# A change to a kernel

A Trainium2 kernel in raw Bass. Each change is traced through the code before it is run; then its result is given, and at the end why.

## The kernel

This version passes the check below. Parts that the changes do not touch are left out, as marked.

~~~python
from contextlib import ExitStack
import concourse.bass as bass
from concourse import mybir
ALU = mybir.AluOpType
ACT = mybir.ActivationFunctionType
F32 = mybir.dt.float32
F32R = mybir.dt.float32r
AX_X = mybir.AxisListType.X
P = 128
EPS = 1e-5
PATCH, STRIDE = 16, 8
HEADS = 8
TOPK = 42
TAKEN = -2.0
def audio_tower(nc, x, tok_W, tok_b, w_qkv, w_out, b_out, w1, b1, w2, b2, router_w, router_b, out):
    B, T, D = x.shape
    E, _, H = w1.shape
    N = out.shape[1]
    M = N + 1
    HD = D // HEADS
    SCALE = float(HD) ** -0.5
    PAIRS = B // 2
    PN, PM = 2 * N, 2 * M
    TOK = B * N
    GP = 4
# ... lines 26 to 31 stand in the diff
    NB = len(blocks)
    NG = NB // 2
    chunks = [(blocks[2 * c][0], blocks[2 * c][1] + blocks[2 * c + 1][1]) for c in range(NG)]
    HALVES = 2 * E
    DROP = E - TOPK
    ROUNDS = -(-DROP // 8)
    LASTDROP = DROP - 8 * (ROUNDS - 1)
    comb_dram = nc.dram_tensor("comb_scratch", (E, TOK), F32).ap()
    with ExitStack() as ctx:
        def sb(name, shape, dt=F32):
            return ctx.enter_context(nc.sbuf_tensor(name, shape, dt))
        def sem(name):
            return ctx.enter_context(nc.semaphore(name))
        ps = ctx.enter_context(nc.psum_tensor("ps", [P, 8, BLK], F32))
        ident = sb("ident", [P, P])
        ones_mean = sb("ones_mean", [P, P])
        ones_row = sb("ones_row", [1, P])
# ... lines 49 to 52 left out
        W_raw = sb("W_raw", [P, D * PATCH])
# ... lines 54 to 56 left out
        rw_sb = sb("rw_sb", [P, E])
        rb_sb = sb("rb_sb", [1, E])
        b1_raw = sb("b1_raw", [P, P])
        b1T = sb("b1T", [P, HALVES])
        b2_sb = sb("b2_sb", [E, D])
        b1_col = sb("b1_col", [P, 4, 1])
        zeros2 = sb("zeros2", [P, 4])
        pool_tick = sb("pool_tick", [P, 1])
        hT = sb("hT", [P, TOK])
        xn = sb("xn", [P, TOK])[:, :]
# ... lines 67 to 72 stand in the diff
        parts_hi = sb("parts_hi", [P, 2 * SLOT], F32R)
        parts_lo = sb("parts_lo", [P, 2 * SLOT], F32R)
        g_hi = parts_hi[:, 0:2 * TOK].rearrange("p (s n) -> p s n", s=2)
        g_lo = parts_lo[:, 0:2 * TOK].rearrange("p (s n) -> p s n", s=2)
        x_hi = sb("x_hi", [P, TOK], F32R)
        x_lo = sb("x_lo", [P, TOK], F32R)
        w_raw = sb("w_raw", [P, 2, 2 * H])
        w_hi = sb("w_hi", [P, 2, 2 * H], F32R)
        w_lo = sb("w_lo", [P, 2, 2 * H], F32R)
        gflat = gbuf[:, :, :].rearrange("p a b -> p (a b)")
        cflat = cbuf[:, :, :].rearrange("p a b -> p (a b)")
        xin = gflat[:, 0:GP * STRIDE * D].rearrange("p (a b) -> p a b", a=GP)
        XTN = STRIDE * GP * PM
        xT_hi = parts_hi[:, 0:2 * XTN].rearrange("p (s r a m) -> p s r a m", s=2, r=STRIDE, a=GP)
        xT_lo = parts_lo[:, 0:2 * XTN].rearrange("p (s r a m) -> p s r a m", s=2, r=STRIDE, a=GP)
        WT_hi = x_hi[:, 0:PATCH * P].rearrange("p (f e) -> p f e", f=PATCH)
        WT_lo = x_lo[:, 0:PATCH * P].rearrange("p (f e) -> p f e", f=PATCH)
        xc, sq, diag = (cflat[:, k * GN:(k + 1) * GN] for k in range(3))
        at = [0]
# ... lines 92 to 99 stand in the diff
        pT = carve(8 * P).rearrange("p (s c n) -> p s c n", s=2, c=4)
        assert at[0] <= 2 * TOK
        o_st = gflat[:, 0:2 * PN].rearrange("p (s n) -> p s n", s=2)
# ... lines 103 to 114 stand in the diff
        s_const = sem("s_const")
        s_bias = sem("s_bias")
        s_small = sem("s_small")
        s_wraw = sem("s_wraw")
        s_wt = sem("s_wt")
        s_wt_hi = sem("s_wt_hi")
        s_wt_lo = sem("s_wt_lo")
        s_xzero = sem("s_xzero")
        s_xin = [sem(f"s_xin{p}") for p in range(GP)]
        s_xt = sem("s_xt")
        s_xt_hi = sem("s_xt_hi")
        s_xt_lo = sem("s_xt_lo")
        s_tok = sem("s_tok")
        s_tok_out = sem("s_tok_out")
# ... lines 129 to 135 stand in the diff
        w_loaded = [sem(f"w_loaded{s}") for s in range(2)]
        c_loaded = [sem(f"c_loaded{s}") for s in range(2)]
        c_first = [[sem(f"c_first{e}{c}") for c in range(3)] for e in range(2)]
        s_acc = sem("s_acc")
        w_split = sem("w_split")
        s_tick = sem("s_tick")
        b1_ready = sem("b1_ready")
        w_hi_done = sem("w_hi_done")
        up_done = sem("up_done")
        gelu_done = sem("gelu_done")
        mul_done = sem("mul_done")
        hi_done = sem("hi_done")
        lo_done = sem("lo_done")
        down_done = sem("down_done")
        s_y = sem("s_y")
        s_yt = sem("s_yt")
        s_yst = sem("s_yst")
        s_out = sem("s_out")
# ... lines 154 to 170 stand in the diff
        EX2 = E // 2 - 1
        @block.sync
        def _(sp):
            nc_ = sp
            nc_.dma_start(W_raw[:, :], tok_W).then_inc(s_wraw, 16)
            sp.wait_ge(s_xzero, 1)
            SPLIT = 32
            def frames(g, p):
                pair = g * GP + p
                rows = x[bass.ds(2 * pair, 2), 0:N * STRIDE, :].rearrange("b (m r) d -> m b (r d)", r=STRIDE)
                sp.dma_start(xin[0:2 * SPLIT, p, :], rows[0:SPLIT, :, :]).then_inc(s_xin[p], 16)
                sp.dma_start(xin[2 * SPLIT:PN, p, :], rows[SPLIT:N, :, :]).then_inc(s_xin[p], 16)
                rest = x[bass.ds(2 * pair, 2), N * STRIDE:T, :].rearrange("b r d -> b (r d)")
                sp.dma_start(xin[PN:PM, p, 0:(T - N * STRIDE) * D], rest).then_inc(s_xin[p], 16)
            for p in range(GP):
                frames(0, p)
            small = [(bias_cols[:, 0:1], tok_b.rearrange("(p a) -> p a", a=1)),
                     (bias_cols[:, 1:2], b_out.rearrange("(p a) -> p a", a=1)),
                     (wqkv_sb[:, :], w_qkv), (wout_sb[:, :], w_out), (rw_sb[:, :], router_w),
                     (rb_sb[:, :], router_b.rearrange("(a e) -> a e", a=1)),
# ... lines 191 to 213 stand in the diff
            with sp.Fori(0, EX2) as i:
                for slot in range(2):
                    sp.wait_ge(w_split, 2 * i + slot + 1)
                    weights(2 * i + 2 + slot, slot)
                    sp.wait_ge(mul_done, (2 * i + slot + 1) * 2 * NG)
                    combine(2 * i + 2 + slot, slot)
            rows = out.rearrange("b n d -> (b n) d").rearrange("(t p) d -> p t d", p=P)
            for c, (t0, t1) in enumerate(OUT_TILES):
                sp.wait_ge(s_yst, c + 1)
                sp.dma_start(rows[:, t0:t1, :], y_st[:, t0:t1, :]).then_inc(s_out, 16)
            sp.wait_ge(s_out, 16 * len(OUT_TILES))
        @block.gpsimd
        def _(pool):
# ... lines 227 to 242 left out
            pool.affine_select(out=parity_mask[:, 0, :], in_=parity_mask[:, 0, :], compare_op=ALU.is_ge, fill=0.0,
                               base=N - 1, pattern=[[0, HD]], channel_multiplier=-1).then_inc(s_const, 1)
            pool.affine_select(out=parity_mask[:, 1, :], in_=parity_mask[:, 1, :], compare_op=ALU.is_ge, fill=0.0,
                               base=-N, pattern=[[0, HD]], channel_multiplier=1).then_inc(s_const, 1)
            pool.wait_ge(s_const, 13)
            pool.affine_select(out=head_mask[:, :], in_=head_mask[:, :], compare_op=ALU.is_ge, fill=0.0, base=HD - 1,
                               pattern=[[HD, HEADS]], channel_multiplier=-1).then_inc(s_const, 1)
            pool.wait_ge(s_const, 14)
            def invert(n, a, dg):
                pool.wait_ge(ln["ve"], n + 1)
                pool.tensor_tensor(inv[0:PN, 1, :], inv[0:PN, 0, :], minus_half[0:PN, :], ALU.pow).then_inc(ln["inv"], 1)
                pool.wait_ge(ln["inv"], n + 1)
                pool.tensor_tensor(dg[0:PN, :].rearrange("p (a n) -> p a n", a=GP),
# ... lines 256 to 284 stand in the diff
                if not first:
                    pool.wait_ge(s_tick, e - 1)
                    pool.wait_ge(down_done, (e - 1) * 2 * NG)
                    pool.tensor_tensor(pool_tick[:, :], eps_cols[:, 0:1], eps_cols[:, 0:1], ALU.add).then_inc(s_tick, 1)
                pool.tensor_copy(w_hi[:, slot, :], w_raw[:, slot, :]).then_inc(w_hi_done, 1)
                pool.wait_ge(w_hi_done, e + 1)
                pool.tensor_tensor(w_lo[:, slot, :], w_raw[:, slot, :], w_hi[:, slot, :].bitcast(F32),
# ... lines 292 to 297 stand in the diff
        @block.tensor
        def _(pe):
            pe.wait_ge(s_const, 14)
            pe.wait_ge(s_wraw, 16)
            Wv = W_raw[:, :].rearrange("e (d f) -> e f d", f=PATCH)
            for f in range(PATCH):
                mm = pe.transpose(ps[:, 4 + f // 4, f % 4 * P:(f % 4 + 1) * P], Wv[:, f, :], ident[:, :])
                if f % 4 == 3:
                    mm.then_inc(s_wt, 1)
            def transpose_frames(g, k, first):
# ... lines 308 to 312 left out
                for c in range(4):
                    r = 4 * half + c
                    mm = pe.transpose(ps[:, k % 4, c * PM:(c + 1) * PM], xin[0:PM, p, r * D:(r + 1) * D],
                                      ident[0:PM, 0:PM])
                mm.then_inc(s_xt, 1)
            def embed(g, f, slot):
# ... lines 319 to 324 left out
                mm = pe.matmul(o, WT_hi[:, f, :], hi, start=False, stop=(f == PATCH - 1))
                if f == PATCH - 1:
                    mm.then_inc(s_tok, 1)
            def mean(g, n):
                if not (isinstance(n, int) and n == 0):
                    pe.wait_ge(ln["xn"], n)
                pe.matmul(ps[:, 7, 0:GN], ones_mean[:, :], hT[:, bass.ds(g * GN, GN)],
                          start=True, stop=True).then_inc(ln["mean"], 1)
            def variance(n, squares):
                pe.wait_ge(ln["sq"], n + 1)
                for a in range(GP):
                    mm = pe.matmul(ps[0:PN, 7, GN + 2 * a:GN + 2 * a + 1], squares[:, a * PN:(a + 1) * PN], ones_mean[:, 0:1],
                                   start=True, stop=True)
                mm.then_inc(ln["var"], 1)
            def spread(n, dg):
                pe.wait_ge(ln["diag"], n + 1)
                pe.matmul(ps[:, 7, 0:GN], ones_sq[0:PN, :], dg[0:PN, :], start=True, stop=True).then_inc(ln["wide"], 1)
# ... lines 342 to 357 left out
            pe.wait_ge(s_wt_lo, 4)
            tokens(0, 0, first=True)
            tokens(1, 1)
            tokens(2, 0)
            with pe.Fori(1, GROUPS // 2 - 1) as j:
# ... lines 363 to 374 stand in the diff
                    pe.wait_ge(at_s["k"], i - 1)
                pe.matmul(ps[:, s, 0:PN], wqkv_sb[:, 0:D], tok, start=True, stop=True)
                pe.matmul(ps[:, s, PN:2 * PN], wqkv_sb[:, D:2 * D], tok, start=True, stop=True)
                pe.wait_ge(at_s["xst"], 2 * i + 2)
                for b in range(2):
# ... lines 380 to 385 stand in the diff
                    pe.wait_ge(at_s["sub"], i - 1)
                for b in range(2):
                    mm = pe.matmul(ps[64 * b:64 * b + 64, 2 + s, 0:HEADS * N], q_st[:, s, b, :], k_blk[:, s, b, :, :],
                                   start=True, stop=True)
                mm.then_inc(at_s["s"], 1)
            def flip(i, s4, first):
# ... lines 392 to 394 left out
                for c in range(4):
                    mm = pe.transpose(ps[0:PN, 4, c * P:(c + 1) * P], prob[:, s4, 2 * c:2 * c + 2, :], ident[:, :])
                mm.then_inc(at_s["t"], 1)
            def weigh(i, s, vs, first):
# ... lines 399 to 401 left out
                for c in range(4):
                    for b in range(2):
                        rows = slice(32 * c, 32 * c + 32)
                        mm = pe.matmul(ps[rows, 5, b * N:(b + 1) * N], v_blk[0:PN, vs, b, rows],
                                       pT[0:PN, s, c, 64 * b:64 * b + N], start=True, stop=True)
# ... lines 407 to 420 stand in the diff
                    flip(i - 3, (q - 3) % 4, t == 3)
                if runs(t, 5):
                    project_out(i - 5, (q - 5) % 2, t == 5)
# ... lines 424 to 456 stand in the diff
                if free:
                    pe.wait_ge(gelu_done, k0 + t - 1)
                cols = slice(j * P, (j + 1) * P)
                o = ps[:, 6 + t % 2, 0:n]
                pe.matmul(o, w_hi[:, slot, cols], x_lo[:, s:s + n], start=True, stop=False)
                pe.matmul(o, w_lo[:, slot, cols], x_hi[:, s:s + n], start=False, stop=False)
                pe.matmul(o, w_hi[:, slot, cols], x_hi[:, s:s + n], start=False, stop=True).then_inc(up_done, 1)
            def down(m0, t, w, gs, last=False):
# ... lines 465 to 468 left out
                cols = slice(H + j * P, H + (j + 1) * P)
# ... lines 470 to 472 left out
                mm = pe.matmul(o, w_hi[:, slot, cols], g_hi[:, gs, s:s + n], start=False, stop=last, skip_group_check=True)
                if last:
                    mm.then_inc(s_acc, 1)
                elif t % 2 == 1:
                    mm.then_inc(down_done, 1)
            def step(n, q):
                for t in range(NB):
                    if t == 0 and q % 2 == 0:
                        pe.wait_ge(w_split, (n + 2) // 2 if isinstance(n, int) else n[1])
                    nn = n if isinstance(n, int) else n[0]
                    up(nn * NB, t, (q // 2, q % 2), True)
# ... lines 484 to 498 stand in the diff
            for t in range(NB):
                down(0, t, (0, 0), 0)
            for n in range(2, 5):
                step(n, n % 4)
            with pe.Fori(1, EX2) as i:
# ... lines 504 to 509 left out
            for c, (t0, t1) in enumerate(OUT_TILES):
# ... lines 511 to 513 left out
                for t in range(t0, t1):
                    mm = pe.transpose(ps[:, 6 + c % 2, (t - t0) * P:(t - t0 + 1) * P], yT[:, t * P:(t + 1) * P], ident[:, :])
                mm.then_inc(s_yt, 1)
        @block.scalar
        def _(act):
# ... lines 519 to 527 left out
            def tokens_out(g, slot):
                act.wait_ge(s_tok, g + 1)
                act.activation(hT[:, bass.ds(g * GN, GN)], ps[:, 4 + slot, 0:GN], ACT.Identity,
                               bias=bias_cols[:, 0:1]).then_inc(s_tok_out, 1)
# ... lines 532 to 544 left out
            act.wait_ge(s_small, 16 * 8)
            tokens(0, 0, first=True)
            with act.Fori(0, GROUPS // 2 - 1) as j:
                tokens(2 * j + 1, 1)
                tokens(2 * j + 2, 0)
# ... lines 550 to 555 stand in the diff
                    act.wait_ge(at_s["qk"], i + 1)
                    s = q % 2
                    act.activation(q_st[:, s, :, 0:N], ps[:, s, 0:PN].rearrange("p (n b) -> p b n", b=2),
                                   ACT.Copy, scale=SCALE)
                    src = ps[0:PN, s, 2 * PN:2 * PN + 2 * D].rearrange("p (c u d) -> p c u d", u=2, d=HD)
                    dst = v_blk[0:PN, q, :, :].rearrange("p b (c u d) -> p (b c) u d", u=2, d=HD)
                    for u in range(2):
                        op = act.activation(dst[:, :, u, :], src[:, :, u, :], ACT.Copy, scale=parity_mask[0:PN, u, 0:1])
                    op.then_inc(at_s["q"], 1)
                if runs(t, 2):
                    act.wait_ge(at_s["sub"], i - 1)
                    s = (q - 2) % 4
                    act.activation(prob[:, s, :, :], prob[:, s, :, :], ACT.Exp).then_inc(at_s["exp"], 1)
                if runs(t, 4):
                    act.wait_ge(at_s["o"], i - 3)
                    act.activation(o_st[:, q % 2, :].rearrange("p (n b) -> p b n", b=2),
                                   ps[:, 5, 0:PN].rearrange("p (b n) -> p b n", b=2), ACT.Copy).then_inc(at_s["ost"], 1)
                if runs(t, 3):
                    act.wait_ge(at_s["t"], i - 2)
                    act.activation(pT[0:PN, (q - 3) % 2, :, :], ps[0:PN, 4, :].rearrange("p (c n) -> p c n", c=4),
                                   ACT.Copy).then_inc(at_s["pt"], 1)
# ... lines 577 to 598 stand in the diff
                act.activation(gbuf[:, gs, s:s + m], ps[:, 6 + t % 2, 0:m], ACT.Gelu,
                               bias=b1_col[:, b, :]).then_inc(gelu_done, 1)
            def high(m, c, gs, free):
                s, n = chunks[c]
                act.wait_ge(mul_done, m + 1)
                if free:
                    act.wait_ge(down_done, m + 1 - 2 * NG)
                act.activation(g_hi[:, gs, s:s + n], gbuf[:, gs, s:s + n], ACT.Copy).then_inc(hi_done, 1)
            def step(n, gs, first, early, q=None):
                b = n if q is None else q
                if b % 2 == 0:
                    act.wait_ge(b1_ready, n // 2 + 1 if q is None else 2 * i + q // 2 + 1)
                for c in range(NG):
# ... lines 612 to 615 left out
                    if c == 0:
                        if not first:
                            high(n * NG - 1, NG - 1, 1 - gs, b >= 3 or q is not None)
                    else:
                        high(n * NG + c - 1, c - 1, gs, not early)
            act.wait_ge(b1_ready, 1)
# ... lines 622 to 630 stand in the diff
                high(NG + c, c, 1, False)
            step(2, 0, False, False)
            step(3, 1, False, False)
            with act.Fori(1, HALVES // 4) as i:
                for q in range(4):
                    step(4 * i + q, q % 2, False, False, q)
            high(HALVES * NG - 1, NG - 1, 1, True)
            for c, (t0, t1) in enumerate(OUT_TILES):
                act.wait_ge(s_yt, c + 1)
                act.activation(y_st[:, t0:t1, :], ps[:, 6 + c % 2, 0:(t1 - t0) * P].rearrange("p (t d) -> p t d", d=D),
                               ACT.Copy).then_inc(s_yst, 1)
        @block.vector
        def _(dve):
            for c in range(4):
                dve.wait_ge(s_wt_hi, c + 1)
                dve.tensor_tensor(WT_lo[:, 4 * c:4 * c + 4, :], ps[:, 4 + c, :].rearrange("p (f e) -> p f e", f=4),
                                  WT_hi[:, 4 * c:4 * c + 4, :].bitcast(F32), ALU.subtract).then_inc(s_wt_lo, 1)
            def frames_lo(g, k, slot):
# ... lines 649 to 651 left out
                dve.tensor_tensor(xT_lo[:, slot, rows, p, :], ps[:, k % 4, 0:4 * PM].rearrange("p (r m) -> p r m", r=4),
                                  xT_hi[:, slot, rows, p, :].bitcast(F32), ALU.subtract).then_inc(s_xt_lo, 1)
            def centre(g, n, c):
                dve.wait_ge(ln["mean"], n + 1)
                dve.tensor_tensor(c, hT[:, bass.ds(g * GN, GN)], ps[:, 7, 0:GN], ALU.subtract).then_inc(ln["xc"], 1)
            def plus_eps(n):
# ... lines 658 to 666 stand in the diff
                        frames_lo(g + 1, k, 1 - slot)
                    if k == 1 and not first:
                        centre(g - 1, g - 1, xc)
# ... lines 670 to 676 stand in the diff
            tokens(0, 0, first=True)
            with dve.Fori(0, GROUPS // 2 - 1) as j:
                tokens(2 * j + 1, 1)
                tokens(2 * j + 2, 0)
# ... lines 681 to 689 stand in the diff
                dve.wait_ge(at_s["q"], i + 1)
                for b in range(2):
                    src = ps[:, s, PN:2 * PN].rearrange("p (n b) -> p b n", b=2)[:, b:b + 1, :]
                    op = dve.tensor_tensor(k_blk[:, s, b, :, :], src.to_broadcast([P, HEADS, N]),
                                           wide_heads(head_mask[:, :]), ALU.mult)
                op.then_inc(at_s["k"], 1)
            def shift(i, s, s4):
                sc = ps[:, 2 + s, 0:HEADS * N].rearrange("p (h n) -> p h n", h=HEADS)
                dve.wait_ge(at_s["s"], i + 1)
                dve.reduce_max(smax[:, s, :], sc, AX_X).then_inc(at_s["mx"], 1)
                dve.wait_ge(at_s["mx"], i + 1)
                dve.tensor_tensor(prob[:, s4, :, :], sc, wide_heads(smax[:, s, :]), ALU.subtract).then_inc(at_s["sub"], 1)
# ... lines 702 to 713 left out
            def attend(i, q, t=None):
                if runs(t, 0):
                    mask(i, q % 2)
                if runs(t, 1):
                    shift(i - 1, (q - 1) % 2, (q - 1) % 4)
                if runs(t, 2):
                    total(i - 2, (q - 2) % 4, t in (2, 3))
                if runs(t, 5):
                    residual(i - 5)
            def norm(g, n, q):
                if q == 1:
                    centre(g, n, xc2)
# ... lines 726 to 783 stand in the diff
                    dve.wait_ge(c_first[cs][c], 16)
                elif loaded is not None:
                    dve.wait_ge(c_loaded[cs], loaded)
                dve.wait_ge(gelu_done, 2 * m + 2)
                dve.tensor_tensor(gbuf[:, gs, s:s + n], gbuf[:, gs, s:s + n], cbuf[:, cs, s:s + n],
                                  ALU.mult).then_inc(mul_done, 1)
            def low(m, c, gs):
                s, n = chunks[c]
                dve.wait_ge(hi_done, m + 1)
                dve.tensor_tensor(g_lo[:, gs, s:s + n], gbuf[:, gs, s:s + n], g_hi[:, gs, s:s + n].bitcast(F32),
                                  ALU.subtract).then_inc(lo_done, 1)
# ... lines 795 to 813 left out
            for g in range(GROUPS):
                cols = slice(g * GN, (g + 1) * GN)
# ... lines 816 to 837 left out
~~~

## The check

Each version is built for the chip and then run in the instruction-level simulator with its race detector on. The run must end, and the outputs must be finite and agree with the reference within bounds. A version can fail by a data race, a semaphore race, a deadlock, NaN or inf, wrong values, a read of memory that it has not written, or a refusal by the build. The simulator fills memory that was never written with NaN and refuses most reads of bytes that still belong to an earlier tile. The race detector takes semaphore waits and drains, with what follows from them, as order. Queue order serves between TensorE's matmuls and transposes, except in the row-tile case below; on another engine it does not order a compute instruction's write after an earlier compute instruction's read, whatever the distance. It also counts as data races, when nothing orders them, two engines on one PSUM bank and 32-partition quadrant, reads included; two matmuls from different row tiles of one tiling mode into one bank and quadrant; and two Pool instructions in which different Q7 cores both read or both write the same 16 partitions, the cores being counted from each operand's start partition. A wait on an engine's compute instruction covers its earlier compute instructions. Most reads of SBUF or PSUM bytes last written under another tensor's name are refused, padding included.

## Change 1, to the kernel above

~~~diff
--- before.py
+++ after.py
@@ -26,6 +26,8 @@
     GROUPS = PAIRS // GP
     GN = GP * PN
     TILES = TOK // P
+    RT = -(-GN // P)
+    rt_cols = [min(k * P, GN - P) for k in range(RT)]
     assert D == P and TOK % P == 0 and H == 2 * P and E * 2 == P and PATCH == 2 * STRIDE
     BLK = 512
     blocks = [(s, min(BLK, TOK - s)) for s in range(0, TOK, BLK)]
@@ -67,6 +69,9 @@
         combT_sb = sb("combT_sb", [E, TOK])
         inv = sb("inv", [P, 2, GP])
         minus_half = sb("minus_half", [P, GP])
+        dve_tick = sb("dve_tick", [P, 1])
+        q_st = sb("q_st", [P, 2, 2, 64])
+        x_st = sb("x_st", [P, 2, 2, 2, N])
         gbuf = sb("gbuf", [P, 2, TOK])
         cbuf = sb("cbuf", [P, 2, TOK])
         SLOT = max(TOK, STRIDE * GP * PM)
@@ -92,8 +97,6 @@
         def carve(cols):
             at[0] += cols
             return cflat[:, at[0] - cols:at[0]]
-        q_st = carve(2 * 128).rearrange("p (s b n) -> p s b n", s=2, b=2)
-        x_st = carve(2 * 4 * N).rearrange("p (s b c n) -> p s b c n", s=2, b=2, c=2)
         k_blk = carve(4 * HEADS * N).rearrange("p (s b h n) -> p s b h n", s=2, b=2, h=HEADS)
         v_blk = carve(8 * D).rearrange("p (s b d) -> p s b d", s=4, b=2)
         prob = carve(4 * HEADS * N).rearrange("p (s h n) -> p s h n", s=4, h=HEADS)
@@ -103,12 +106,14 @@
         smax = gflat[:, 320:320 + 2 * HEADS].rearrange("p (s h) -> p s h", s=2)
         ssum = gflat[:, 352:352 + 2 * HEADS].rearrange("p (s h) -> p s h", s=2)
         xc2, sq2, diag2 = (gflat[:, TOK + k * GN:TOK + (k + 1) * GN] for k in range(3))
-        RW = TILES * E
-        rp = cflat[:, 0:RW].rearrange("p (t e) -> p t e", e=E)
-        re = cflat[:, RW:2 * RW].rearrange("p (t e) -> p t e", e=E)
-        rs = cflat[:, 2 * RW:3 * RW].rearrange("p (t e) -> p t e", e=E)
-        rtop = cflat[:, 3 * RW:3 * RW + 8 * TILES].rearrange("p (t k) -> p t k", k=8)
-        rmax, rinv, rneg, rsum = (cflat[:, 3 * RW + (8 + k) * TILES:3 * RW + (9 + k) * TILES] for k in range(4))
+        xg = gflat[:, TOK + 3 * GN:TOK + 4 * GN]
+        GW = RT * E
+        comb = W_raw[:, 0:GROUPS * GW]
+        rflat = sb("rflat", [P, 3 * GW + 12 * RT])
+        rp, rs, re = (rflat[:, k * GW:(k + 1) * GW].rearrange("p (t e) -> p t e", e=E) for k in range(3))
+        rw = 3 * GW
+        rtop = rflat[:, rw:rw + 8 * RT].rearrange("p (t k) -> p t k", k=8)
+        rmax, rinv, rneg, rsum = (rflat[:, rw + (8 + k) * RT:rw + (9 + k) * RT] for k in range(4))
         combT = combT_sb[:, :]
         yT = gflat[:, 0:TOK]
         y_st = cflat[:, 0:TOK].rearrange("p (t d) -> p t d", d=D)
@@ -129,7 +134,7 @@
         ln = {k: sem(f"s_ln_{k}") for k in ("mean", "xc", "sq", "var", "ve", "inv", "diag", "wide", "xn")}
         at_s = {k: sem(f"s_at_{k}") for k in ("xst", "qk", "q", "k", "vm", "s", "mx", "sub", "exp", "sum", "rec", "p", "t", "pt", "o",
                                               "ost", "pr", "res", "zero")}
-        r_s = {k: sem(f"s_r_{k}") for k in ("xh", "lg", "dve", "sub", "act", "neg", "inv", "ex", "cw", "t", "ct", "b2")}
+        r_s = {k: sem(f"s_r_{k}") for k in ("xh", "xl", "lg", "dve", "sub", "act", "neg", "inv", "ex", "cw", "t", "ct", "b2")}
         s_dram = [sem(f"s_dram{c}") for c in range(3)]
         s_b1t = sem("s_b1t")
         s_b1 = sem("s_b1")
@@ -154,17 +159,20 @@
         LAG = 5
         def runs(t, lag):
             return t is None or lag <= t < PAIRS + lag
-        def turns(eng, attend, norm, more=lambda t: None):
-            for t in range(2 * GP):
+        def turns(eng, attend, norm, route):
+            for t in range(3 * GP):
                 attend(t, t % 4, t)
-            with eng.Fori(2, GROUPS) as j:
+                if t >= 2 * GP:
+                    norm(0, GROUPS, t % 4)
+            with eng.Fori(3, GROUPS) as j:
                 for q in range(4):
                     attend(4 * j + q, q)
                     norm(j - 2, GROUPS + j - 2, q)
+                    route(j - 3, q)
             for t in range(PAIRS, PAIRS + 2 * GP):
                 attend(t, t % 4, t)
-                norm(GROUPS - 2 + (t - PAIRS) // 4, 2 * GROUPS - 2 + (t - PAIRS) // 4, t % 4)
-                more(t - PAIRS)
+                norm(t // 4 - 2, GROUPS + t // 4 - 2, t % 4)
+                route(t // 4 - 3, t % 4)
         block = ctx.enter_context(nc.Block())
         OUT_TILES = [(t, min(t + 4, TILES)) for t in range(0, TILES, 4)]
         XT_STEPS = 2 * GP
@@ -191,23 +199,23 @@
                      (b1_raw[:, :], b1.rearrange("e (j h) -> (e j) h", j=2)), (b2_sb[:, :], b2)]
             for dst, src in small:
                 sp.dma_start(dst, src).then_inc(s_small, 16)
+            def weights(e, slot):
+                sp.dma_start(w_raw[:, slot, 0:H], w1[bass.ds(e, 1), :, :].rearrange("a d h -> d (a h)")).then_inc(w_loaded[slot], 16)
+                sp.dma_start(w_raw[:, slot, H:2 * H].rearrange("p (j d) -> p j d", j=2),
+                             w2[bass.ds(e, 1), :, :].rearrange("a (j p) d -> p (a j) d", j=2)).then_inc(w_loaded[slot], 16)
+            for e in range(2):
+                weights(e, e)
             with sp.Fori(1, GROUPS) as g:
                 for p in range(GP):
                     sp.wait_ge(s_xt, (g - 1) * XT_STEPS + 2 * p + 2)
                     frames(g, p)
-            def weights(e, slot):
-                sp.dma_start(w_raw[:, slot, 0:H], w1[bass.ds(e, 1), :, :].rearrange("a d h -> d (a h)")).then_inc(w_loaded[slot], 16)
-                sp.dma_start(w_raw[:, slot, H:2 * H].rearrange("p (j d) -> p j d", j=2),
-                             w2[bass.ds(e, 1), :, :].rearrange("a (j p) d -> p (a j) d", j=2)).then_inc(w_loaded[slot], 16)
             def combine(e, slot):
                 sp.dma_start(cbuf[:, slot, :], comb_dram[bass.ds(e, 1), :].to_broadcast([P, TOK])).then_inc(c_loaded[slot], 16)
-            for e in range(2):
-                weights(e, e)
             for c, (s, n) in enumerate(chunks):
-                sp.wait_ge(r_s["ct"], 2 * c + 2)
+                sp.wait_ge(r_s["ct"], -(-(s + n) // GN))
+                if c == 0:
+                    sp.wait_ge(at_s["res"], PAIRS)
                 sp.dma_start(comb_dram[:, s:s + n], combT[:, s:s + n]).then_inc(s_dram[c], 16)
-            sp.wait_ge(r_s["t"], TILES)
-            for c, (s, n) in enumerate(chunks):
                 sp.wait_ge(s_dram[c], 16)
                 for e in range(2):
                     sp.dma_start(cbuf[:, e, s:s + n], comb_dram[e:e + 1, s:s + n].to_broadcast([P, n])).then_inc(c_first[e][c], 16)
@@ -256,29 +264,7 @@
                                    ident[0:PN, 0:PN].rearrange("p (a n) -> p a n", a=1).to_broadcast([PN, GP, PN]),
                                    inv[0:PN, 1, :].rearrange("p (a n) -> p a n", n=1).to_broadcast([PN, GP, PN]),
                                    ALU.mult).then_inc(ln["diag"], 1)
-            with pool.Fori(0, GROUPS) as g:
-                invert(g, 0, diag)
-            pool.wait_ge(ln["xn"], GROUPS)
             pool.memset(q_st[:, :, :, :], 0.0).then_inc(at_s["zero"], 1)
-            def attend(i, q, t=None):
-                if runs(t, 0):
-                    if t is None or t >= 2:
-                        pool.wait_ge(at_s["qk"], i - 1)
-                    src = xn[:, bass.ds(i * PN, PN)].rearrange("p (n b) -> p b n", b=2)
-                    for c in range(2):
-                        pool.tensor_copy(x_st[:, q % 2, :, c, :], src).then_inc(at_s["xst"], 1)
-                if runs(t, 3):
-                    pool.wait_ge(at_s["rec"], i - 2)
-                    s = (q - 3) % 4
-                    pool.tensor_tensor(prob[:, s, :, :], prob[:, s, :, :],
-                                       ssum[:, s % 2, :].rearrange("p (h a) -> p h a", a=1).to_broadcast([P, HEADS, N]),
-                                       ALU.mult).then_inc(at_s["p"], 1)
-            def norm(g, n, q):
-                if q == 3:
-                    invert(n, 1, diag2)
-            turns(pool, attend, norm)
-            pool.wait_ge(r_s["xh"], 1)
-            pool.tensor_tensor(x_lo[:, :], xn, x_hi[:, :].bitcast(F32), ALU.subtract).then_inc(r_s["xh"], 1)
             def split(e, slot, use):
                 first = isinstance(use, int)
                 pool.wait_ge(w_loaded[slot], 32 * (use + 1))
@@ -292,6 +278,37 @@
                                    ALU.subtract).then_inc(w_split, 1)
             for e in range(2):
                 split(e, e, 0)
+            with pool.Fori(0, GROUPS - 1) as g:
+                invert(g, 0, diag)
+            def stage(i, s):
+                src = xn[:, bass.ds(i * PN, PN)].rearrange("p (n b) -> p b n", b=2)
+                for c in range(2):
+                    pool.tensor_copy(x_st[:, s, :, c, :], src).then_inc(at_s["xst"], 1)
+            pool.wait_ge(ln["xn"], 1)
+            for i in range(2):
+                stage(i, i)
+            invert(GROUPS - 1, 0, diag)
+            pool.wait_ge(ln["xn"], GROUPS)
+            def attend(i, q, t=None):
+                if runs(t, 0) and (t is None or t >= 2):
+                    pool.wait_ge(at_s["qk"], i - 1)
+                    stage(i, q % 2)
+                if runs(t, 3):
+                    pool.wait_ge(at_s["rec"], i - 2)
+                    s = (q - 3) % 4
+                    pool.tensor_tensor(prob[:, s, :, :], prob[:, s, :, :],
+                                       ssum[:, s % 2, :].rearrange("p (h a) -> p h a", a=1).to_broadcast([P, HEADS, N]),
+                                       ALU.mult).then_inc(at_s["p"], 1)
+            def norm(g, n, q):
+                if q == 3:
+                    invert(n, 1, diag2)
+            def route(g, q):
+                if q == 1:
+                    pool.wait_ge(r_s["xh"], g + 1)
+                    cols = bass.ds(g * GN, GN)
+                    pool.tensor_tensor(x_lo[:, cols], xg, x_hi[:, cols].bitcast(F32), ALU.subtract).then_inc(r_s["xl"], 1)
+            turns(pool, attend, norm, route)
+            route(GROUPS - 1, 1)
             with pool.Fori(0, EX2) as i:
                 for slot in range(2):
                     split(2 * i + 2 + slot, slot, i + 1)
@@ -363,12 +380,7 @@
                 tokens(2 * j + 1, 1)
                 tokens(2 * j + 2, 0)
             tokens(GROUPS - 1, 1, last=True)
-            pe.wait_ge(s_tok_out, GROUPS)
-            mean(GROUPS - 1, GROUPS - 1)
-            variance(GROUPS - 1, sq)
-            spread(GROUPS - 1, diag)
             pe.wait_ge(s_small, 16 * 8)
-            pe.wait_ge(ln["xn"], GROUPS)
             def project_in(i, s, first):
                 tok = xn[:, bass.ds(i * PN, PN)]
                 if not first:
@@ -380,6 +392,14 @@
                     mm = pe.matmul(ps[0:PN, s, 2 * PN + b * D:2 * PN + (b + 1) * D], x_st[:, s, b, :, :],
                                    wqkv_sb[:, 2 * D:3 * D], start=True, stop=True)
                 mm.then_inc(at_s["qk"], 1)
+            pe.wait_ge(s_tok_out, GROUPS)
+            mean(GROUPS - 1, GROUPS - 1)
+            pe.transpose(ps[:, 6, 0:P], b1_raw[:, :], ident[:, :]).then_inc(s_b1t, 1)
+            project_in(0, 0, True)
+            variance(GROUPS - 1, sq)
+            project_in(1, 1, True)
+            spread(GROUPS - 1, diag)
+            pe.wait_ge(ln["xn"], GROUPS)
             def scores(i, s, first):
                 pe.wait_ge(at_s["k"], i + 1)
                 if not first:
@@ -407,14 +427,16 @@
                 mm.then_inc(at_s["o"], 1)
             def project_out(i, s, first):
                 pe.wait_ge(at_s["ost"], i + 1)
-                if not first:
+                if first:
+                    pe.wait_ge(s_b1, 1)
+                else:
                     pe.wait_ge(at_s["res"], i)
                 pe.matmul(ps[:, 6, 0:PN], wout_sb[:, :], o_st[:, s, :], start=True, stop=True).then_inc(at_s["pr"], 1)
             def attend(i, q, t=None):
                 if runs(t, 4):
                     weigh(i - 4, q % 2, q % 4, t == 4)
-                if runs(t, 0):
-                    project_in(i, q % 2, t in (0, 1))
+                if runs(t, 0) and (t is None or t >= 2):
+                    project_in(i, q % 2, False)
                 if runs(t, 1):
                     scores(i - 1, (q - 1) % 2, t in (1, 2))
                 if runs(t, 3):
@@ -424,33 +446,32 @@
             def norm(g, n, q):
                 if q == 1:
                     pe.wait_ge(at_s["res"], GP * (g + 1))
+                    if not (isinstance(g, int) and g == 0):
+                        pe.wait_ge(r_s["sub"], g)
                     mean(g, n)
                 if q == 2:
                     variance(n, sq2)
                 if q == 3:
                     spread(n, diag2)
-            def logits(t):
-                c = t // 8
-                n = min(8, TILES - 8 * c)
-                if t % 8 == 0:
-                    pe.matmul(ps[:, c, 0:n * E], ones_row[:, :], rb_sb[:, :].rearrange("p (a e) -> p a e", a=1)
-                              .to_broadcast([1, n, E]), start=True, stop=False, skip_group_check=True)
-                mm = pe.matmul(ps[:, c, t % 8 * E:(t % 8 + 1) * E], xn[:, t * P:(t + 1) * P], rw_sb[:, :],
-                               start=False, stop=(t % 8 == n - 1), skip_group_check=True)
-                if t % 8 == n - 1:
+            def route(g, q):
+                if q == 0:
+                    pe.wait_ge(ln["xn"], GROUPS + g + 1)
+                    pe.matmul(ps[:, 7, 0:RT * E], ones_row[:, :], rb_sb[:, :].rearrange("p (a e) -> p a e", a=1)
+                              .to_broadcast([1, RT, E]), start=True, stop=False, skip_group_check=True)
+                    for k, at_col in enumerate(rt_cols):
+                        mm = pe.matmul(ps[:, 7, k * E:(k + 1) * E], xg[:, at_col:at_col + P], rw_sb[:, :],
+                                       start=False, stop=(k == RT - 1), skip_group_check=True)
                     mm.then_inc(r_s["lg"], 1)
-            def more(t):
-                if t == 3:
-                    pe.wait_ge(at_s["sub"], PAIRS)
-                    pe.wait_ge(ln["xn"], 2 * GROUPS - 2)
-                if 3 <= t < 7:
-                    for k in range(4 * (t - 3), 4 * (t - 2)):
-                        logits(k)
-            turns(pe, attend, norm, more)
-            pe.wait_ge(ln["xn"], 2 * GROUPS)
-            for t in range(16, TILES):
-                logits(t)
-            pe.transpose(ps[:, 3, 0:P], b1_raw[:, :], ident[:, :]).then_inc(s_b1t, 1)
+            turns(pe, attend, norm, route)
+            route(GROUPS - 1, 0)
+            def combine(g, bank):
+                pe.wait_ge(r_s["cw"], g + 1)
+                for k, at_col in enumerate(rt_cols):
+                    mm = pe.transpose(ps[0:E, bank, at_col:at_col + P], comb[:, (g * RT + k) * E:(g * RT + k + 1) * E],
+                                      ident[:, :])
+                mm.then_inc(r_s["t"], 1)
+            for g in range(NB):
+                combine(g, g)
             def up(k0, t, w, free):
                 s, n = blocks[t]
                 slot, j = w
@@ -484,15 +505,15 @@
                     pq = (q - 1) % 4
                     down((nn - 1) * NG, t, (pq // 2, pq % 2), pq % 2)
             pe.wait_ge(w_split, 1)
-            pe.wait_ge(r_s["xh"], 2)
+            pe.wait_ge(r_s["sub"], GROUPS)
+            pe.wait_ge(r_s["xl"], GROUPS)
             for j in range(2):
                 for t in range(NB):
                     up(j * NB, t, (0, j), j or t >= 2)
-            for t in range(TILES):
-                if t % 8 == 0:
-                    pe.wait_ge(r_s["cw"], t // 8 + 1)
-                pe.transpose(ps[0:E, t // 4, t % 4 * P:(t % 4 + 1) * P], re[:, t, :], ident[:, :]).then_inc(r_s["t"], 1)
-            pe.wait_ge(r_s["ct"], NB)
+            for g in range(NB, GROUPS):
+                pe.wait_ge(gelu_done, NB + g - 1)
+                combine(g, g)
+            pe.wait_ge(r_s["ct"], GROUPS)
             for t, (s, n) in enumerate(blocks):
                 mm = pe.matmul(ps[:, t, 0:n], b2_sb[:, :], combT[:, s:s + n], start=True, stop=False, skip_group_check=True)
             mm.then_inc(r_s["b2"], 1)
@@ -550,6 +571,8 @@
             tokens(GROUPS - 1, 1, last=True)
             tokens_out(GROUPS - 1, 1)
             square(GROUPS - 1, xc, sq)
+            act.wait_ge(s_b1t, 1)
+            act.activation(b1T[:, :], ps[:, 6, 0:P], ACT.Copy).then_inc(s_b1, 1)
             act.wait_ge(at_s["zero"], 1)
             def attend(i, q, t=None):
                 if runs(t, 0):
@@ -577,22 +600,27 @@
             def norm(g, n, q):
                 if q == 1:
                     square(n, xc2, sq2)
-            turns(act, attend, norm)
-            act.wait_ge(ln["xn"], 2 * GROUPS)
-            for c in range(3):
-                v = slice(8 * c, min(8 * c + 8, TILES))
-                act.wait_ge(r_s["sub"], c + 1)
-                act.activation(rp[:, v, :], rp[:, v, :], ACT.Exp).then_inc(r_s["act"], 1)
-                act.wait_ge(r_s["act"], c + 1)
-                act.activation(rs[:, v, ::-1], rp[:, v, :], ACT.Copy, scale=-1.0).then_inc(r_s["neg"], 1)
-            act.activation(x_hi[:, :], xn, ACT.Copy).then_inc(r_s["xh"], 1)
-            act.wait_ge(s_b1t, 1)
-            act.activation(b1T[:, :], ps[:, 3, 0:P], ACT.Copy).then_inc(s_b1, 1)
-            for c in range(3):
-                act.wait_ge(r_s["inv"], c + 1)
-                for t in range(8 * c, min(8 * c + 8, TILES)):
-                    op = act.activation(re[:, t, :], rp[:, t, :], ACT.Exp, scale=rinv[:, t:t + 1], bias=rneg[:, t:t + 1])
-                op.then_inc(r_s["ex"], 1)
+            def route(g, q):
+                if q == 0:
+                    act.wait_ge(r_s["sub"], g + 1)
+                    act.activation(rp, rp, ACT.Exp).then_inc(r_s["act"], 1)
+                    act.wait_ge(r_s["act"], g + 1)
+                    act.activation(rs[:, :, ::-1], rp, ACT.Copy, scale=-1.0).then_inc(r_s["neg"], 1)
+                if q == 1:
+                    act.activation(x_hi[:, bass.ds(g * GN, GN)], xg, ACT.Copy).then_inc(r_s["xh"], 1)
+                if q == 2:
+                    act.wait_ge(r_s["inv"], g + 1)
+                    for k in range(RT):
+                        op = act.activation(re[:, k, :], rp[:, k, :], ACT.Exp, scale=rinv[:, k:k + 1], bias=rneg[:, k:k + 1])
+                    op.then_inc(r_s["ex"], 1)
+            turns(act, attend, norm, route)
+            for q in range(3):
+                route(GROUPS - 1, q)
+            def combine(g, bank):
+                act.wait_ge(r_s["t"], g + 1)
+                act.activation(combT[:, g * GN:(g + 1) * GN], ps[0:E, bank, 0:GN], ACT.Copy).then_inc(r_s["ct"], 1)
+            for g in range(NB):
+                combine(g, g)
             def gelu(n, t, gs, b):
                 s, m = blocks[t]
                 act.wait_ge(up_done, n * NB + t + 1)
@@ -622,9 +650,8 @@
             for n in range(2):
                 for t in range(NB):
                     gelu(n, t, n, n)
-            for t, (s, n) in enumerate(blocks):
-                act.wait_ge(r_s["t"], min(4 * t + 4, TILES))
-                act.activation(combT[:, s:s + n], ps[0:E, t, 0:n], ACT.Copy).then_inc(r_s["ct"], 1)
+            for g in range(NB, GROUPS):
+                combine(g, g)
             for c in range(NG):
                 high(c, c, 0, False)
             for c in range(NG - 1):
@@ -658,9 +685,9 @@
                 dve.wait_ge(ln["var"], n + 1)
                 dve.tensor_tensor(inv[0:PN, 0, :], ps[0:PN, 7, GN:GN + 2 * GP].rearrange("p (a b) -> p a b", b=2)[:, :, 0],
                                   eps_cols[0:PN, :], ALU.add).then_inc(ln["ve"], 1)
-            def normal(g, n, c):
+            def normal(dst, n, c):
                 dve.wait_ge(ln["wide"], n + 1)
-                dve.tensor_tensor(xn[:, bass.ds(g * GN, GN)], c, ps[:, 7, 0:GN], ALU.mult).then_inc(ln["xn"], 1)
+                dve.tensor_tensor(dst, c, ps[:, 7, 0:GN], ALU.mult).then_inc(ln["xn"], 1)
             def tokens(g, slot, last=False, first=False):
                 for k in range(XT_STEPS):
                     if not last:
@@ -670,7 +697,7 @@
                     if k == 4 and not first:
                         plus_eps(g - 1)
                     if k == 7 and not first:
-                        normal(g - 1, g - 1, xc)
+                        normal(xn[:, bass.ds((g - 1) * GN, GN)], g - 1, xc)
             for k in range(XT_STEPS):
                 frames_lo(0, k, 0)
             dve.wait_ge(s_const, 14)
@@ -681,9 +708,14 @@
             tokens(GROUPS - 1, 1, last=True)
             centre(GROUPS - 1, GROUPS - 1, xc)
             plus_eps(GROUPS - 1)
-            normal(GROUPS - 1, GROUPS - 1, xc)
+            normal(xn[:, (GROUPS - 1) * GN:GROUPS * GN], GROUPS - 1, xc)
             dve.wait_ge(s_const, 14)
             dve.wait_ge(ln["xn"], GROUPS)
+            def hidden_biases(e, slot):
+                dve.tensor_tensor(b1_col[:, 2 * slot:2 * slot + 2, 0], b1T[:, bass.ds(2 * e, 2)], zeros2[:, 0:2],
+                                  ALU.add).then_inc(b1_ready, 1)
+            dve.wait_ge(s_b1, 1)
+            hidden_biases(0, 0)
             def wide_heads(v):
                 return v.rearrange("p (h a) -> p h a", a=1).to_broadcast([P, HEADS, N])
             def mask(i, s):
@@ -726,58 +758,55 @@
                 if q == 2:
                     plus_eps(n)
                 if q == 3:
-                    normal(g, n, xc2)
-            turns(dve, attend, norm)
-            def hidden_biases(e, slot):
-                dve.tensor_tensor(b1_col[:, 2 * slot:2 * slot + 2, 0], b1T[:, bass.ds(2 * e, 2)], zeros2[:, 0:2],
-                                  ALU.add).then_inc(b1_ready, 1)
-            count = [0]
-            def chain(op):
-                count[0] += 1
+                    if not (isinstance(g, int) and g == 0):
+                        dve.wait_ge(r_s["xl"], g)
+                    normal(xg, n, xc2)
+            CHAIN = 2 * ROUNDS + 7
+            def wide(v):
+                return v.rearrange("p (t a) -> p t a", a=1).to_broadcast([P, RT, E])
+            def chain(g, k, op, tick=False):
                 op.then_inc(r_s["dve"], 1)
-            def chained():
-                dve.wait_ge(r_s["dve"], count[0])
-            def wide(v):
-                return v.rearrange("p (t a) -> p t a", a=1).to_broadcast([P, v.shape[1], E])
-            parts = [slice(8 * c, min(8 * c + 8, TILES)) for c in range(3)]
-            for c, v in enumerate(parts):
-                scores = ps[:, c, 0:(v.stop - v.start) * E].rearrange("p (t e) -> p t e", e=E)
-                dve.wait_ge(r_s["lg"], c + 1)
-                chain(dve.reduce_max(rmax[:, v], scores, AX_X))
-                chained()
-                dve.tensor_tensor(rp[:, v, :], scores, wide(rmax[:, v]), ALU.subtract).then_inc(r_s["sub"], 1)
-            for c, v in enumerate(parts):
-                dve.wait_ge(r_s["act"], c + 1)
-                chain(dve.reduce_sum(rsum[:, v], rp[:, v, :], AX_X))
-                chained()
-                chain(dve.reciprocal(rinv[:, v], rsum[:, v]))
-                chained()
-                dve.tensor_scalar(rneg[:, v], rinv[:, v], -1.0, None, ALU.mult).then_inc(r_s["inv"], 1)
-            dve.wait_ge(s_b1, 1)
-            hidden_biases(0, 0)
-            for c, v in enumerate(parts):
-                dve.wait_ge(r_s["neg"], c + 1)
-                for rnd in range(ROUNDS):
-                    for t in range(v.start, v.stop):
-                        op = dve.max(rtop[:, t, :], rs[:, t, :])
-                    chain(op)
-                    chained()
-                    if rnd == ROUNDS - 1:
-                        chain(dve.memset(rtop[:, v, LASTDROP:8], TAKEN))
-                        chained()
-                    for t in range(v.start, v.stop):
-                        op = dve.match_replace(rs[:, t, :], rtop[:, t, :], rs[:, t, :], TAKEN)
-                    chain(op)
-                    chained()
-                dve.wait_ge(r_s["ex"], c + 1)
-                chain(dve.scalar_tensor_tensor(out=re[:, v, :], in0=rs[:, v, ::-1], scalar=TAKEN / 2 - 0.5, in1=re[:, v, :],
-                                               op0=ALU.is_gt, op1=ALU.mult))
-                chained()
-                chain(dve.reduce_sum(rsum[:, v], re[:, v, :], AX_X))
-                chained()
-                chain(dve.reciprocal(rsum[:, v], rsum[:, v]))
-                chained()
-                dve.tensor_tensor(re[:, v, :], re[:, v, :], wide(rsum[:, v]), ALU.mult).then_inc(r_s["cw"], 1)
+                dve.wait_ge(r_s["dve"], g * CHAIN + k)
+                if tick:
+                    dve.memset(dve_tick[:, :], 0.0)
+            def search(g, rnd, k):
+                for t in range(RT):
+                    op = dve.max(rtop[:, t, :], rs[:, t, :])
+                chain(g, k, op, rnd < ROUNDS - 1)
+                if rnd == ROUNDS - 1:
+                    k += 1
+                    chain(g, k, dve.memset(rtop[:, :, LASTDROP:8], TAKEN), True)
+                for t in range(RT):
+                    op = dve.match_replace(rs[:, t, :], rtop[:, t, :], rs[:, t, :], TAKEN)
+                chain(g, k + 1, op, rnd < ROUNDS - 1)
+            def route(g, q):
+                if q == 0:
+                    scores = ps[:, 7, 0:RT * E].rearrange("p (t e) -> p t e", e=E)
+                    dve.wait_ge(r_s["lg"], g + 1)
+                    chain(g, 1, dve.reduce_max(rmax, scores, AX_X))
+                    dve.tensor_tensor(rp, scores, wide(rmax), ALU.subtract).then_inc(r_s["sub"], 1)
+                if q == 1:
+                    dve.wait_ge(r_s["act"], g + 1)
+                    chain(g, 2, dve.reduce_sum(rsum, rp, AX_X))
+                    chain(g, 3, dve.reciprocal(rinv, rsum))
+                    dve.wait_ge(r_s["neg"], g + 1)
+                    dve.tensor_scalar(rneg, rinv, -1.0, None, ALU.mult).then_inc(r_s["inv"], 1)
+                    search(g, 0, 4)
+                if q == 2:
+                    search(g, 1, 6)
+                if q == 3:
+                    search(g, 2, 8)
+                    dve.wait_ge(r_s["ex"], g + 1)
+                    chain(g, 11, dve.scalar_tensor_tensor(out=re, in0=rs[:, :, ::-1], scalar=TAKEN / 2 - 0.5, in1=re,
+                                                          op0=ALU.is_gt, op1=ALU.mult))
+                    chain(g, 12, dve.reduce_sum(rsum, re, AX_X))
+                    chain(g, 13, dve.reciprocal(rsum, rsum))
+                    dve.tensor_tensor(comb[:, bass.ds(g * GW, GW)].rearrange("p (t e) -> p t e", e=E), re, wide(rsum),
+                                      ALU.mult).then_inc(r_s["cw"], 1)
+            assert ROUNDS == 3
+            turns(dve, attend, norm, route)
+            for q in range(4):
+                route(GROUPS - 1, q)
             def mul(m, c, gs, cs, loaded, first):
                 s, n = chunks[c]
                 if first:
~~~

### Trace

1. Hunks in order.
- RT and rt_cols: router tiles per group.
- q_st, x_st, dve_tick: new tensors. q_st and x_st leave the carve of cflat.
- xg in gflat at TOK+3GN; comb inside W_raw; rflat holds rp, rs, re, rtop, rmax, rinv, rneg, rsum.
- Semaphore xl added.
- turns: 12 head steps, Fori(3, GROUPS), 8 tail steps, and a route stage.
- SP: weights before the frames loop; comb_dram chunks wait on ct, chunk 0 also on res.
- Pool: q_st memset and both splits earlier; pairs 0 and 1 staged early; x_lo per group.
- PE: project_in(0) and (1) before spread; b1 transpose into bank 6; logits in bank 7; combine into bank g.
- ACT: b1T early; exp, negate, x_hi and re per group; combT per group.
- DVE: normal takes a destination; hidden_biases early; the search in four quarters.

2. Shapes. E = 64, DROP = 22, ROUNDS = 3, LASTDROP = 6. The three chunks give NB = 6, so TOK lies above 2560 and at most 3072. The batch is not printed; GROUPS = 8, N = 42 serves as example: TOK = 2688, GN = 336, RT = 3, rt_cols = 0, 128, 208. comb needs 8·192 = 1536 of W_raw's 2048 columns. xg ends at TOK+4GN = 4032, below 5376. GROUPS = 6, N = 56 would give GN = 448, RT = 4, comb 1536. SBUF grows by about 6 KiB; some sizes are left out, but the printed large tensors come to roughly 185 KiB of about 208.

3. Can early project_in(0) read an unwritten xn or x_st? Before it PE runs `mean(GROUPS - 1, GROUPS - 1)`, which waits xn ≥ GROUPS-1, so group 0 is present. It waits xst ≥ 2, and project_in(1) xst ≥ 4. Pool stages both after `pool.wait_ge(ln["xn"], 1)`, before `invert(GROUPS - 1, 0, diag)`. Pool's earlier inverts need only groups up to GROUPS-2, which the xn wait shows finished. No cycle arises. Banks 0 and 1 last held frames; DVE's frames_lo of the last group precedes normal(GROUPS-2) on DVE, and that same xn wait covers it.

4. ACT may now start attend(0) before the last first-norm is over. Does v_blk hit live xc, sq or diag? Those are cflat[0:24N]. With q_st and x_st gone, k_blk is cflat[0:32N] and v_blk starts at 32N, so v_blk is clear of them. k_blk overlaps, but only DVE writes it, after `dve.wait_ge(ln["xn"], GROUPS)`, by which time spread has read diag. q_st is zeroed before `act.wait_ge(at_s["zero"], 1)`.

5. Bank 6. The b1 transpose follows s_wt_lo ≥ 4 and s_small. ACT copies it out after square(GROUPS-1) and increments s_b1; project_out's first call waits s_b1 ≥ 1. DVE waits s_b1 after its own centre, so ACT's square is not starved. b1_col is then ready before the first gelu.

6. Bank 7 is shared by mean, variance, spread and logits. At j = 3, q = 0, PE waits xn ≥ GROUPS+1 (normal(0) at step 11 has read the bank) and writes logits of group 0. DVE reduces, then subtracts with sub = 1. At q = 1, mean for group 1 waits `r_s["sub"], g` with g = 1. A middle trip, j = 5: mean for group 3 waits sub ≥ 3, after groups 0 to 2. Last: `pe.wait_ge(r_s["sub"], GROUPS)` stands before the first up. The Trainium skill's PSUM page says `first_mm` clears a whole bank's bits on the quadrants that the matmul writes; of these four only logits accumulate, and nothing comes between their bias matmul and their last matmul.

7. xg has one copy. Readers are PE (lg), ACT (xh) and Pool (xl). DVE's next normal waits xl ≥ g; Pool had waited xh; DVE itself waited lg in route q = 0. All three readers are ordered. x_hi overlays WT_hi, but ACT's write follows sub, which follows lg, behind every embed on PE.

8. Chain counts. reduce_max 1, reduce_sum 2, reciprocal 3, search 4-5, 6-7, then 8, memset 9, replace 10, then 11, 12, 13. CHAIN = 2·3+7 = 13, so group g's values are 13g+k with no gap; group 7 ends at 104.

9. Same-engine hazards: the Trainium skill's Vector page warns that the drain does not secure a read after a write. Each dependent op follows a chain wait. Is rsum overwritten under the previous comb multiply, which increments only cw? The next reduce_sum comes after the wait on reduce_max, a later DVE instruction, so that wait covers the multiply. dve_tick memsets are separated by chain waits likewise.

10. Cross-engine reuse of rflat. DVE's new rp follows ex ≥ g in the previous q = 3. ACT's negation into rs follows sub ≥ g+1, issued behind the previous scalar_tensor_tensor. ACT's re follows inv ≥ g+1, behind the previous comb multiply. rinv and rneg are rewritten after ex.

11. turns coverage. norm(0) runs at steps 8-11, norm(j-2) for j = 3 to 7 gives 1 to 5, the tail gives 6 and 7. route gives 0 to 4, then 5 and 6, then 7 explicitly. ACT's omitted route q = 3 and Pool's single q = 1 match their bodies. Within a step each wait points to an earlier step or an acyclic chain in the same one; for example DVE q = 3 waits ex from ACT q = 2, fed by inv from DVE q = 1.

12. combine. Banks 0-5 are free once route(GROUPS-1, 0) has waited xn ≥ 2·GROUPS. Overlapping columns 208-255 are written twice by PE with the same tokens. Groups 6 and 7 go to banks 6 and 7 after gelu_done ≥ 11 and 12; units 10 and 11 are the last users. ct ≥ GROUPS precedes the b2 matmuls and the next up. ACT runs 12 gelus, then combine 6 and 7, the order PE feeds it.

13. SP chunk waits: ceil(1024/336) = 4, ceil(2048/336) = 7, ceil(2688/336) = 8. Chunk 0's ct could be met while attention still uses cflat only if res were absent; `sp.wait_ge(at_s["res"], PAIRS)` holds it, behind all attention work. rflat and comb lie outside cbuf. w_raw is its own tensor, so early weights and splits touch nothing live.

14. The second norm no longer lands in xn. Printed readers of xn afterwards are gone, replaced by xg. The last DVE lines are left out and are not guessed at.

15. No fault was found. The riskiest new access is DVE's overwrite of single-copy xg while three engines read the former group; `dve.wait_ge(r_s["xl"], g)`, with the lg wait before it, closes it. The forecast is a pass, with the remaining doubt on left-out lines.

Verdict before the run: it passes the check (chance of passing: 85 in 100).

### Result

The version passed the check.

## Why change 1 passed

A near version deadlocked:

~~~text
DeadlockException: Deadlock detected!
simulate(): machine quiescent with 12 timeline(s) still parked — deadlock:
  Core 0: ACT waits for PE, PE waits for ACT.
  The program has branches, so an instruction said to be still to come may never run.
  Core 0: ACT is stuck at I-2971 (Activation, kernel.py:621): s_r_t (Sem155) is 7 and must be >= 8. PE I-1894 (Matmult, kernel.py:470) would add 1, but comes 3 instructions after I-1891, where PE is stuck.
[cut]
~~~

From that version to this one:

~~~diff
--- before.py
+++ after.py
@@ -512,5 +512,5 @@
                     up(j * NB, t, (0, j), j or t >= 2)
             for g in range(NB, GROUPS):
-                pe.wait_ge(gelu_done, NB + g)
+                pe.wait_ge(gelu_done, NB + g - 1)
                 combine(g, g)
             pe.wait_ge(r_s["ct"], GROUPS)
~~~

The riskiest place is PSUM banks 6 and 7, where the last router groups are transposed between two runs of expert matmuls. `up` writes `ps[:, 6 + t % 2, 0:n]`, so with NB = 6 the twelve matmul groups before the combine loop end with unit 10 on bank 6 and unit 11 on bank 7. Bank 6 is therefore free at gelu_done = 11 and bank 7 at 12. `pe.wait_ge(gelu_done, NB + g - 1)` asks for exactly 11 at g = 6 and 12 at g = 7.

ACT can supply no more by then. It runs two rounds of six gelus, then `combine(g, g)`, which waits `r_s["t"], g + 1`.

The near version's `NB + g` asked for 12 and then 13. The thirteenth gelu lies behind ACT's combine(7), which waits for s_r_t ≥ 8, while PE's transposes for g = 7 lie behind the wait for 13. The message shows this ring: s_r_t is 7, ACT needs 8, and the Matmult that would add 1 comes 3 instructions after the one where PE is stuck. The text of that PE instruction is cut, but the message says that PE waits for ACT, and between PE's combine(6) and that Matmult only the wait for 13 is on a count that ACT raises. The deciding rule comes from the code: a wait may not ask for a count produced only behind the other engine's dependent wait.

On a chip. No chip run of this version is shown, and a pass in the simulator leaves that open.

The trace in hindsight. The forecast was right. Step 12 decided it: "gelu_done ≥ 11 and 12; units 10 and 11 are the last users" recounts correctly, and it gives ACT's order of 12 gelus before combine 6 and 7.

False for GROUPS = 8: step 2, "about 6 KiB": its example N = 42 adds 1205 words, 4820 bytes; only its other size, N = 56, adds 6084 bytes. For N = 42 the printed tensors also come to about 166 KiB, not "roughly 185 KiB". False: step 1, "the search in four quarters": route has four quarters, but `search` is called only in q = 1, 2 and 3. False: step 13, "could be met while attention still uses cflat only if res were absent": ct follows PE's combine, which comes after `pe.wait_ge(at_s["res"], GP * (g + 1))` has reached 32, so the added res wait is redundant.

The near message confirms step 2's example: s_r_t must reach 8, so GROUPS is 8, not 6. Steps 2 and 14 touched left-out lines; the pass settles step 14's for the simulator only.

To carry over. When work from one engine is slotted into a PSUM bank between two runs of another consumer's work, count the bank's last user exactly, and check that the awaited count is reached before that consumer itself waits for the slotted work.
